# Weight streaming for the dense GEMM units: per-slice loads and their completion semaphores

A Trainium2 kernel in raw Bass, reviewed for correctness before it was run.

## The reference

~~~python
import numpy as np
import jax
import jax.numpy as jnp
def _softmax(x, axis=-1):
    return jax.nn.softmax(x, axis=axis)
def _gelu(x):
    return jax.nn.gelu(x, approximate=True)
def _silu(x):
    return jax.nn.silu(x)
def _sigmoid(x):
    return jax.nn.sigmoid(x)
def _layernorm(x, axis=-1, eps=1e-05):
    m = jnp.mean(x, axis=axis, keepdims=True)
    v = jnp.var(x, axis=axis, keepdims=True)
    return (x - m) / jnp.sqrt(v + eps)
def _scatter_add(tgt, idx, src, axis=0):
    return tgt.at[idx].add(src)
def _segment_sum(src, seg, n):
    return jax.ops.segment_sum(src, seg, n)
kernel_name = 'mk_gnn_resnorm_d2_gnn_r8_ab593d'
def setup_inputs(seed: int=0):
    np.random.seed(seed)
    _w = jnp.asarray
    def _rec_inputs():
        import jax
        import jax.numpy as jnp
        _gk = jax.random.key(seed)
        x = -6.415e-05 + 1 * jax.random.normal(jax.random.fold_in(_gk, 1), (1250, 1024), jnp.float32)
        src = jax.random.randint(jax.random.fold_in(_gk, 2), (20000,), 0, 1250, jnp.int32)
        dst = jax.random.randint(jax.random.fold_in(_gk, 3), (20000,), 0, 1250, jnp.int32)
        _o = jnp.argsort(dst, stable=True)
        src = src[_o]
        dst = dst[_o]
        edge_type_8 = jax.random.randint(jax.random.fold_in(_gk, 12), (20000,), 0, 8, jnp.int32)
        return (x, src, dst, edge_type_8)
    x, src, dst, edge_type_8 = _rec_inputs()
    def _L0_gnn_setup():
        import jax, jax.numpy as jnp
        import numpy as np
        N, D, R, E = (1250, 1024, 8, 10000)
        def _rgcn(x, edge_index, edge_type, weight, root, bias):
            src, dst = (edge_index[0], edge_index[1])
            msgs = x[src]
            out = x @ root + bias
            n = x.shape[0]
            for r in range(weight.shape[0]):
                mask = (edge_type == r).astype(x.dtype)
                sums = jax.ops.segment_sum(msgs * mask[:, None], dst, num_segments=n)
                cnt = jax.ops.segment_sum(mask, dst, num_segments=n)
                mean = sums / jnp.maximum(cnt, 1.0)[:, None]
                out = out + mean @ weight[r]
            return out
        key = jax.random.key(seed)
        ks = jax.random.split(key, 8)
        s = 1.0 / np.sqrt(D)
        x = jax.random.normal(ks[0], (N, D), dtype=jnp.float32)
        edge_index = jax.random.randint(ks[1], (2, E), 0, N, dtype=jnp.int64)
        edge_type = jax.random.randint(ks[2], (E,), 0, R, dtype=jnp.int64)
        weight = jax.random.normal(ks[3], (R, D, D), dtype=jnp.float32) * s
        root = jax.random.normal(ks[4], (D, D), dtype=jnp.float32) * s
        bias = jnp.zeros((D,), dtype=jnp.float32)
        w_gate = jax.random.normal(ks[5], (2 * D, D), dtype=jnp.float32) * (1.0 / np.sqrt(2 * D))
        b_gate = jnp.zeros((D,), dtype=jnp.float32)
        return {'x': x, 'edge_index': edge_index, 'edge_type': edge_type, 'weight': weight, 'root': root, 'bias': bias, 'w_gate': w_gate, 'b_gate': b_gate}
    _L0_gnn_all = _L0_gnn_setup()
    _L0_gnn_in = {k: v for k, v in _L0_gnn_all.items() if k in ('weight', 'root', 'bias', 'w_gate', 'b_gate')}
    del _L0_gnn_all
    def _L1_gnn_setup():
        import jax, jax.numpy as jnp
        import numpy as np
        N_NODES = 1250
        N_EDGES = 20000
        DIM = 1024
        key = jax.random.key(seed)
        k1, k2, k3 = jax.random.split(key, 3)
        x = jax.random.normal(k1, (N_NODES, DIM), dtype=jnp.float32)
        edge_index = jax.random.randint(k2, (2, N_EDGES), 0, N_NODES, dtype=jnp.int64)
        W = jax.random.normal(k3, (DIM, DIM), dtype=jnp.float32) * (1.0 / np.sqrt(DIM))
        b = jnp.zeros((DIM,), dtype=jnp.float32)
        return {'x': x, 'edge_index': edge_index, 'W': W, 'b': b}
    _L1_gnn_all = _L1_gnn_setup()
    _L1_gnn_in = {k: v for k, v in _L1_gnn_all.items() if k in ('W', 'b')}
    del _L1_gnn_all
    return {'x': x, 'src': src, 'dst': dst, 'edge_type_8': edge_type_8, 'L0_gnn_weight': _L0_gnn_in['weight'], 'L0_gnn_root': _L0_gnn_in['root'], 'L0_gnn_bias': _L0_gnn_in['bias'], 'L0_gnn_w_gate': _L0_gnn_in['w_gate'], 'L0_gnn_b_gate': _L0_gnn_in['b_gate'], 'L1_gnn_W': _L1_gnn_in['W'], 'L1_gnn_b': _L1_gnn_in['b']}
def reference(x, src, dst, edge_type_8, L0_gnn_weight, L0_gnn_root, L0_gnn_bias, L0_gnn_w_gate, L0_gnn_b_gate, L1_gnn_W, L1_gnn_b):
    import jax
    import jax.numpy as jnp
    def _L0_gnn_ref(x, edge_index, edge_type, weight, root, bias, w_gate, b_gate):
        import jax, jax.numpy as jnp
        import numpy as np
        N, D, R, E = (1250, 1024, 8, 10000)
        def _rgcn(x, edge_index, edge_type, weight, root, bias):
            src, dst = (edge_index[0], edge_index[1])
            msgs = x[src]
            out = x @ root + bias
            n = x.shape[0]
            for r in range(weight.shape[0]):
                mask = (edge_type == r).astype(x.dtype)
                sums = jax.ops.segment_sum(msgs * mask[:, None], dst, num_segments=n)
                cnt = jax.ops.segment_sum(mask, dst, num_segments=n)
                mean = sums / jnp.maximum(cnt, 1.0)[:, None]
                out = out + mean @ weight[r]
            return out
        u = _rgcn(x, edge_index, edge_type, weight, root, bias)
        z = jnp.concatenate([u, x], axis=1) @ w_gate + b_gate
        h = jnp.tanh(u) * z + x * (1.0 - z)
        return h
    def _L1_gnn_ref(x, edge_index, W, b):
        import jax, jax.numpy as jnp
        import numpy as np
        N_NODES = 1250
        N_EDGES = 20000
        DIM = 1024
        n = x.shape[0]
        loops = jnp.arange(n, dtype=edge_index.dtype)
        src = jnp.concatenate([edge_index[0], loops])
        dst = jnp.concatenate([edge_index[1], loops])
        deg = jax.ops.segment_sum(jnp.ones_like(dst, dtype=x.dtype), dst, num_segments=n)
        dinv = jnp.where(deg > 0, jax.lax.rsqrt(deg), jnp.zeros_like(deg))
        norm = dinv[src] * dinv[dst]
        h = x @ W
        msg = h[src] * norm[:, None]
        out = jax.ops.segment_sum(msg, dst, num_segments=n) + b
        return jax.nn.relu(out)
    edge_index = jnp.stack([src, dst])
    x = _layernorm(x + _L0_gnn_ref(x, edge_index, edge_type_8, L0_gnn_weight, L0_gnn_root, L0_gnn_bias, L0_gnn_w_gate, L0_gnn_b_gate), axis=-1)
    x = _layernorm(x + _L1_gnn_ref(x, edge_index, L1_gnn_W, L1_gnn_b), axis=-1)
    return x
_drawn_inputs = setup_inputs
def setup_inputs(seed=0):
    import zlib
    import numpy as np
    out = dict(_drawn_inputs(seed))
    spreads = {'L0_gnn_bias': (0.0, 0.1), 'L0_gnn_b_gate': (0.0, 0.1), 'L1_gnn_b': (0.0, 0.1)}
    factors = {}
    for name, (base, spread) in spreads.items():
        noise = np.random.default_rng([zlib.crc32(name.encode()), seed]).standard_normal(out[name].shape)
        drawn = base * np.exp(spread * noise) if base else spread * noise
        out[name] = jnp.asarray(drawn.astype(out[name].dtype))
    for name, factor in factors.items():
        out[name] = (out[name] * factor).astype(out[name].dtype)
    return out
~~~

## The kernel before

This version passed the check below.

Parts that the change does not touch are left out, as marked.

~~~python
import concourse.bass as bass
from concourse import mybir
from contextlib import ExitStack
F32 = mybir.dt.float32
F32R = mybir.dt.float32r
F16 = mybir.dt.float16
BF16 = mybir.dt.bfloat16
I32 = mybir.dt.int32
I16 = mybir.dt.int16
ALU = mybir.AluOpType
ACT = mybir.ActivationFunctionType
AXIS_X = mybir.AxisListType.X
P = 128
N, D, R, E = 1250, 1024, 8, 20000
NT = (N + P - 1) // P
NPAD = NT * P
LAST = N - (NT - 1) * P
KT = D // P
HW = 512
EPART, ECOL = 125, E // 125
PAIR = 2 * P
OFFSETS_JT = NT - 3
NPAIR = (E + NT * (PAIR - 1)) // PAIR
ETILES = 2 * NPAIR
NKEY = NT * R
FAR = 1 << 20
RING = 8
EPS = 1e-5
UNITS_Y = 2 * R
TILES_BODY = 2 * NT
SUBSTEPS = 2 * TILES_BODY
YROWS = R * NPAD
NCOL = NPAD // 2
HIGH_CELL = 1 << 16
EXACT = 256
AHEAD = 2
SETUP_STEP = 128
COUNT_FROM, COUNT_TO = 133, 213
RUN0_FROM, RUN0_TO = 226, 311
RUN1_FROM, RUN1_TO = 325, 396
TURN_STEP = 398
SUMS0_STEP, SUMS1_STEP = 220, 320
STEPS_ALL = SUBSTEPS * (UNITS_Y + 4) // 2
# ... lines 44 to 47 left out
COUNT_PAIRS = spread(COUNT_FROM, COUNT_TO)
# ... lines 49 to 57 left out
def gnn_resnorm_kernel(nc, x, src, dst, edge_type, w_rel, w_root, b_root, w_gate, b_gate, w_gcn, b_gcn, out):
    def dram(name, shape, dt=F32):
        return nc.dram_tensor(name, shape, dt, kind="Internal").ap()
    y_d = dram("y", ((UNITS_Y + 4) * NPAD, HW))
    agg_d = dram("agg", (NPAD, HW))
    x1_d = dram("x1", (NPAD, D))
# ... lines 64 to 69 left out
    with ctx:
        KB = 1024
# ... lines 72 to 88 left out
        XHI = place("XHI", [P, KT * NPAD], F32R, "xt_hi")
        XLO = place("XLO", [P, KT * NPAD], F32R, "xt_lo")
        WHI = place("WHI", [P, 2 * KT * HW], F32R, "w_hi")
        WLO = place("WLO", [P, 2 * KT * HW], F32R, "w_lo")
        WORK = place("WORK", [P, 7 * D], F32, "work")
        SPHI = place("SPHI", [P, 2 * D], F32R, "split_hi")
        SPLO = place("SPLO", [P, 2 * D], F32R, "split_lo")
        STAGE = place("STAGE", [P, 2, HW], F32, "stage")
        ONEHOT = place("ONEHOT", [P, 2, 2, P], F32R, "onehot")
        xhi = XHI[:, :].rearrange("p (k n) -> p k n", k=KT)
        xlo = XLO[:, :].rearrange("p (k n) -> p k n", k=KT)
        GCN = 2 * KT * HW
        gcn_hi = XHI[:, 0:GCN].rearrange("p (k n) -> p k n", k=KT)
        gcn_lo = XLO[:, 0:GCN].rearrange("p (k n) -> p k n", k=KT)
        UT = GCN
        ut_hi, ut_lo = XHI[:, UT:UT + D], XLO[:, UT:UT + D]
        sp0_hi, sp0_lo = SPHI[:, 0:D], SPLO[:, 0:D]
        BIAS_GATE = place("BIAS_GATE", [P, D], F32, "xt_lo", (UT + D) * 4)
        BIAS_GCN = place("BIAS_GCN", [P, D], F32, "xt_hi", 4 * NPAD * 4)
        wraw = place("WRAW", [P, 2 * KT * HW], F32, "w_lo")[:, :].rearrange("p (b k n) -> p b k n", b=2, k=KT)
        gcn_raw = place("GCNRAW", [P, GCN], F32, "xt_lo")[:, :].rearrange("p (k n) -> p k n", k=KT)
        whi = WHI[:, :].rearrange("p (b k n) -> p b k n", b=2, k=KT)
# ... lines 111 to 115 left out
        HST_HI = place("HST_HI", [P, D], F32R, "stage")
        HST_LO = place("HST_LO", [P, D], F32R, "xt_hi", (UT + D) * 4)
        CIN = [place("CIN0", [P, NPAD], I16, "raw_w"), place("CIN1", [P, NPAD], I16, "stage")]
        U = WORK[:, 0:NT * HW].rearrange("p (g n) -> p g n", g=NT)
        COUNT = WORK[:, 0:NT * NPAD // 2].bitcast(I16).rearrange("p (g n) -> p g n", g=NT)
        RAW2 = place("RAW2", [P, 2, HW], F32, "raw_w")
        RAW3 = place("RAW3", [P, 2, HW], F32, "early")
        raw = [WORK[:, 5 * D + r * HW:5 * D + (r + 1) * HW] for r in range(4)] + [RAW2[:, 0, :], RAW2[:, 1, :], RAW3[:, 0, :], RAW3[:, 1, :]]
        ROWS = len(raw)
        XIN = WORK[:, 5 * D:7 * D].rearrange("p (r n) -> p r n", r=2)
        ROOT = WORK[:, 6 * D:7 * D]
        USUM = place("USUM", [P, D], F32, "raw_w")[:, :]
        SUMS = place("SUMS", [P, HW], F32, "onehot")[:, :]
        XROWS = place("XROWS", [P, D], F32, "records")[:, :]
        TANH_MAIN = place("TANH", [P, D], F32, "early")[:, :]
        TANH_SECOND = place("TANH1", [P, D], F32, "stage")[:, :]
        GATE = [place("GATE", [P, D], F32, "split_hi", 4 * D)[:, :], WORK[:, 0:D]]
        TANH_ODD = WORK[:, D:2 * D]
        X1 = [place("X1", [P, D], F32, "split_lo", 4 * D)[:, :], WORK[:, 5 * D:6 * D]]
        HLAST = place("HLAST", [P, 2, D], F32R, "work")
        res = [WORK[:, (2 + b) * D:(3 + b) * D] for b in range(2)]
        result = [WORK[:, (5 + b) * D:(6 + b) * D] for b in range(2)]
        CHUNK = 16
        KEYHOT = place("KEYHOT", [P, 2, CHUNK, NKEY], F16, "split_hi")
        LOCHOT = place("LOCHOT", [P, 2, CHUNK, P], F16, "split_lo")
        DSTHOT = place("DSTHOT", [P, 4, NCOL], BF16, "split_hi")
        SRCHOT = place("SRCHOT", [P, 4, P], BF16, "split_hi", 4 * NCOL * 2)
        TALLY = place("TALLY", [P, 2, NCOL], I32, "split_lo")
        WORTH = place("WORTH", [P, ETILES], F32, "raw_w")
        PADREC = place("PADREC", [P, ETILES, 4], I32, "split_hi")
        MEMB = WORK[0:EPART, 0:NT * ECOL].rearrange("p (g c) -> p g c", g=NT)
        SCAN = [WORK[0:EPART, (1 + b) * NT * ECOL:(2 + b) * NT * ECOL].rearrange("p (g c) -> p g c", g=NT) for b in range(2)]
        def temp(n, dt=F32):
            return WORK[0:EPART, NT * ECOL + n * ECOL:NT * ECOL + (n + 1) * ECOL].bitcast(dt)
        T_SRC, T_DST, T_TYPE, T_LOC, T_GRP, T_GRPF = temp(0, I32), temp(1, I32), temp(2, I32), temp(3, I32), temp(4, I32), temp(5)
        T_LOCF = temp(6)
        O_POS = temp(0)
        O_POSI, O_LANE, O_TILE = temp(1, I32), temp(2, I32), temp(3, I32)
        EARLIER = WORK[0:EPART, 3 * NT * ECOL:3 * NT * ECOL + EPART]
        ONES = WORK[0:EPART, 3 * NT * ECOL + P:3 * NT * ECOL + 2 * P]
        KEY = place("KEY", [EPART, ECOL], F32, "onehot")
        REC = place("REC", [P, ETILES, 4], I32, "records")
        RREC = place("RREC", [P, 2, RING, 4], I32, "records", 20 * ETILES)
        W_EDGE = place("W_EDGE", [P, ETILES], F32, "records", 16 * ETILES)
        IOTA = small("IOTA", [P, P], F16)
        IDX = small("IDX", [P, 2, RING], I32)
        WGOT = small("WGOT", [P, 2, RING], F32)
        IDENT = small("IDENT", [P, P], F32)
        GROUP = small("GROUP", [1, NPAIR], I32)
        DINV = small("DINV", [P, NT], F32)
        SRC_LOC = place("SRC_LOC", [P, ETILES], F32, "early")
        CELL = place("CELL", [P, ETILES], F32, "early", 4 * ETILES)
        ADDR = place("ADDR", [EPART, ECOL], I32, "early", 8 * ETILES)
        COLS = place("COLS", [P, NCOL], F16, "early", 8 * ETILES + 4 * ECOL)
        INV = place("INV", [P, NKEY], F32, "early", 8 * ETILES + 4 * ECOL + 2 * NCOL)
        T10 = place("T10", [P, 4, NT], F32, "onehot", 768)
        T10I = place("T10I", [P, NT], I32, "onehot", 928)
        DEG = place("DEG", [P, NT], F32, "onehot", 1792)
        DEG_MAX = small("DEG_MAX", [P, 1], F32)
        LARGE = small("LARGE", [1, 1], I32)
        STATS = small("STATS", [P, 2, 6], F32)
        MV = small("MV", [P, 2], F32)
        VAR = small("VAR", [P, 1], F32)
        RSTD = small("RSTD", [P, 1], F32)
        MINUS_HALF = small("MINUS_HALF", [P, NT], F32)
        assert base <= nc.sbuf_usable_end, (base, nc.sbuf_usable_end)
        PAIRSUM = place("PAIRSUM", [1, 2, NPAIR], F32, "onehot", 1024)
        PG = ctx.enter_context(nc.psum_tensor("PG", [P, 4, HW], F32))
        PM = ctx.enter_context(nc.psum_tensor("PM", [P, 4, HW], F32))
        def sem(name):
            return ctx.enter_context(nc.semaphore(name))
        x_in = [sem(f"x_in{b}") for b in range(2)]
        x_turned = sem("x_turned")
        x_hi = sem("x_hi")
        x_split = sem("x_split")
        w0_in = [sem(f"w0_in{k}") for k in range(KT)]
        w_in = [sem(f"w_in{b}") for b in range(2)]
        w_hi = sem("w_hi")
        w_split = sem("w_split")
        gemm_done = sem("gemm_done")
        evac_done = sem("evac_done")
        y_out = [sem(f"y_out{b}") for b in range(2)]
        edges_in = sem("edges_in")
        consts = sem("consts")
        rows_total = sem("rows_total")
        offsets = sem("offsets")
        pos_ready = sem("pos_ready")
        pad_set = sem("pad_set")
        pad_out = sem("pad_out")
        idx_set = sem("idx_set")
        w_ready = sem("w_ready")
        scattered = [sem(f"scattered{b}") for b in range(2)]
        sorted_in = sem("sorted_in")
        chunk_ready = sem("chunk_ready")
        chunk_done = sem("chunk_done")
        inv_ready = sem("inv_ready")
        inv_out = sem("inv_out")
        w_got = [sem(f"w_got{b}") for b in range(2)]
        deg_ready = sem("deg_ready")
        dinv_ready = sem("dinv_ready")
        hot_ready = sem("hot_ready")
        cells_done = sem("cells_done")
        deg_max_ready = sem("deg_max_ready")
        deg_max_turned = sem("deg_max_turned")
        large_ready = sem("large_ready")
        cells_taken = sem("cells_taken")
        cells_added = sem("cells_added")
# ... lines 223 to 265 left out
        res_in = [sem(f"res_in{b}") for b in range(2)]
        bias1_in = sem("bias1_in")
        out_ready = sem("out_ready")
        out_done = [sem(f"out_done{b}") for b in range(2)]
        passed_pool = sem("passed_pool")
        passed_dve = sem("passed_dve")
        dve_chain = sem("dve_chain")
        pool_chain = sem("pool_chain")
        block = ctx.enter_context(nc.Block())
        def tanh_of(t):
            if t == 1:
                return TANH_SECOND
            return TANH_ODD if t % 2 else TANH_MAIN
        def u_parts(t):
            return (ut_hi, ut_lo) if t == 1 else (sp0_hi, sp0_lo)
        def x1_parts(t):
            return (sp0_hi, sp0_lo) if t == NT - 2 else (ut_hi, ut_lo)
        def z_bank(t):
            return 2 if t == 1 else 0
        def h_bank(t):
            return 0 if t == NT - 2 else 2
        def counts_of(d, b):
            if d == 0:
                return SPHI[:, 0:NPAD], SPLO[:, 0:NPAD]
            return XHI[:, b * NPAD:(b + 1) * NPAD], XLO[:, b * NPAD:(b + 1) * NPAD]
        def after(eng, s, value):
            if not (isinstance(value, int) and value <= 0):
                eng.wait_ge(s, value)
        @block.sync
        def _(sp):
            def load_w(raw, b, weight, h):
                for c in range(2):
                    rows = weight[c * (D // 2):(c + 1) * (D // 2), h * HW:(h + 1) * HW]
                    sp.dma_start(raw[:, c * (KT // 2):(c + 1) * (KT // 2), :],
                                 rows.rearrange("(k p) n -> p k n", p=P)).then_inc(w_in[b], 16)
            def load_unit(n, b, weight, h):
                sp.wait_ge(gemm_done, (n - 1) * NT)
                load_w(wraw[:, b, :, :], b, weight, h)
            def load_x(t):
                if t >= 2:
                    sp.wait_ge(x_turned, 2 * (t - 1))
                rows = min(P, N - t * P)
                sp.dma_start(XIN[0:rows, t % 2, :], x[t * P:t * P + rows, :]).then_inc(x_in[t % 2], 16)
            def first_unit(k):
                sp.dma_start(wraw[:, 0, k, :], w_rel[0][k * P:(k + 1) * P, 0:HW]).then_inc(w0_in[k], 16)
            load_x(0)
            load_x(1)
            for k in range(KT):
                first_unit(k)
            for temp_i, a in ((T_SRC, src), (T_DST, dst), (T_TYPE, edge_type)):
                sp.dma_start(temp_i, a.rearrange("(p c) -> p c", p=EPART)).then_inc(edges_in, 16)
            load_x(2)
            load_x(3)
            load_w(wraw[:, 1, :, :], 1, w_rel[1], 0)
            for t in range(4, NT):
                load_x(t)
            for h in range(2):
                for i in range(1 - h, R // 2):
                    for b in range(2):
                        weight = w_rel[bass.ds(2 * i + b, 1), :, :].rearrange("a p n -> (a p) n")
                        load_unit(2 * i + (b + h * R), b, weight, h)
            for n, (weight, h) in enumerate([(w_root, 0), (w_root, 1), (w_gate[D:2 * D], 0), (w_gate[D:2 * D], 1),
                                             (w_gate[0:D], 0)]):
                load_unit(UNITS_Y + n, n % 2, weight, h)
            root_d, gate_d = (y_d[u * NPAD:(u + 2) * NPAD, :].rearrange("(h n) c -> n h c", h=2) for u in (UNITS_Y, UNITS_Y + 2))
            def load_root(t):
                sp.dma_start(ROOT.rearrange("p (h n) -> p h n", h=2), root_d[bass.ds(t * P, P), :, :]).then_inc(u_in, 16)
            def load_u(t):
                after(sp, u_ready, t)
                sp.dma_start(SUMS, agg_d[bass.ds(t * P, P), :]).then_inc(u_in, 16)
                load_root(t)
            def load_gate(t):
                if t == 1:
                    sp.wait_ge(u_ready, 2)
                after(sp, mixed, t - 1)
                sp.dma_start(GATE[t % 2].rearrange("p (h n) -> p h n", h=2), gate_d[bass.ds(t * P, P), :, :]).then_inc(gate_in[t % 2], 16)
            def load_rows(t):
                after(sp, mixed, t)
                rows = min(P, N - t * P)
                sp.dma_start(XROWS[0:rows, :], x[t * P:t * P + rows, :]).then_inc(rows_in, 16)
            for b in range(2):
                sp.wait_ge(y_out[b], 16 * (UNITS_Y + 2) * NT // 2)
            sp.wait_ge(agg_out, 16)
            sp.wait_ge(msg_split, 2 * ETILES - (ROWS - 4))
            load_root(0)
            sp.wait_ge(msg_split, 2 * ETILES - (ROWS - 6))
            sp.dma_start(USUM[:, 0:HW], agg_d[0:P, :]).then_inc(sums0_in, 16)
            load_u(1)
            sp.wait_ge(gemm_done, (UNITS_Y + 4) * NT)
            for k in range(KT):
                sp.dma_start(wraw[:, 1, k, :], w_gate[k * P:(k + 1) * P, HW:D]).then_inc(w0_in[k], 16)
            load_u(2)
            sp.dma_start(BIAS_GATE[:, :], b_gate.partition_broadcast(P)).then_inc(bias_gate_in, 16)
            for b in range(2):
                sp.wait_ge(y_out[b], 16 * (UNITS_Y + 4) * NT // 2)
            load_gate(0)
            load_rows(0)
            load_gate(1)
            load_u(3)
            for t in range(1, NT):
                if t + 1 < NT:
                    load_gate(t + 1)
                load_rows(t)
                if t + 3 < NT:
                    load_u(t + 3)
            def load_c(d, b):
                after(sp, c_split, d - 1)
                sp.dma_start(CIN[b][:, :], count_d[:, bass.ds(d * NPAD, NPAD)]).then_inc(c_in[b], 16)
            def load_res(d, b):
                after(sp, out_ready, d - 1)
                sp.dma_start(res[b], x1_d[bass.ds(d * P, P), :]).then_inc(res_in[b], 16)
            sp.wait_ge(tanh_done, NT)
            load_c(0, 0)
            sp.wait_ge(z_done, NT)
            for s in range(KT):
                sp.wait_ge(h_out, 32 * (s + 1))
                sp.dma_start(hhi[:, s, :].bitcast(F32), hhi_d[s * P:(s + 1) * P, :]).then_inc(h_in[s], 16)
                sp.dma_start(hlo[:, s, :].bitcast(F32), hlo_d[s * P:(s + 1) * P, :]).then_inc(h_in[s], 16)
            load_c(1, 1)
            for b in range(2):
                sp.wait_ge(x1_out[b], 16 * NT // 2)
# ... lines 387 to 395 left out
        def _(pool):
# ... lines 397 to 451 left out
            IDX_BASE = 2 * 2 * turns
# ... lines 453 to 471 left out
            for i in range(1, turns_w):
                for b in range(2):
                    weight_half(i, b, False)
            for b in range(2):
                pool.wait_ge(w_got[b], 16 * RING * turns_w)
                nc.gpsimd.tensor_copy(W_EDGE[:, (turns_w - 1) * 2 * RING + b * RING:(turns_w - 1) * 2 * RING + (b + 1) * RING],
                                      WGOT[:, b, :]).then_inc(w_ready, 1)
            pool.wait_ge(cells_added, NPAIR + AHEAD)
            pool.dma_start(count_d, COUNT.rearrange("p g n -> p (g n)")).then_inc(count_out, 16)
            def bias_into_sums(run):
                pool.dma_start(U[:, 0, :], b_root[run * HW:(run + 1) * HW].partition_broadcast(P)).then_inc(bias_in, 16)
            pool.wait_ge(count_out, 16)
            bias_into_sums(0)
            for run in range(2):
                for b in range(2):
                    pool.wait_ge(y_out[b], 16 * R * NT // 2 * (run + 1))
                pool.wait_ge(work_clear, run + 1)
                for tile in range(ETILES):
                    after(pool, msg_split, tile + run * ETILES - (ROWS - 1))
                    pool.sem_inc(passed_pool, 1)
                    pool.indirect_dma_start(
                        out=raw[tile % ROWS], out_offset=None, in_=y_d[0:(run + 1) * YROWS, :],
                        in_offset=bass.IndirectOffsetOnAxis(ap=REC[:, tile, 0:1], axis=0),
                        bounds_check=(run + 1) * YROWS - 1, oob_is_err=False).then_inc(got[tile % ROWS], 16)
                if run == 0:
                    pool.wait_ge(pair_added, NPAIR + AHEAD)
                    pool.dma_start(agg_d[0:NPAD, :].rearrange("(g p) n -> p g n", p=P), U).then_inc(agg_out, 16)
                    pool.wait_ge(agg_out, 16)
                    bias_into_sums(1)
            pool.wait_ge(gemm_done, (UNITS_Y + 4) * NT)
            pool.wait_ge(w0_in[KT - 1], 32)
            for h in range(2):
                for c in range(2):
                    rows = w_gcn[c * (D // 2):(c + 1) * (D // 2), h * HW:(h + 1) * HW]
                    pool.dma_start(gcn_raw[:, c * (KT // 2):(c + 1) * (KT // 2), h * HW:(h + 1) * HW],
                                   rows.rearrange("(k p) n -> p k n", p=P)).then_inc(gcn_in[2 * h + c], 16)
            def gcn_low(h, k):
                pool.wait_ge(gcn_high_done, h * KT + k + 1)
                cols = slice(h * HW, (h + 1) * HW)
                nc.gpsimd.tensor_tensor(gcn_lo[:, k, cols], gcn_raw[:, k, cols], gcn_hi[:, k, cols].bitcast(F32),
                                        ALU.subtract).then_inc(gcn_split, 1)
            def rstd(t):
                pool.wait_ge(var_ready, t + 1)
                nc.gpsimd.tensor_tensor(RSTD[:, :], VAR[:, :], MINUS_HALF[:, 0:1], ALU.pow).then_inc(rstd_ready, 1)
            for k in range(KT // 2):
                gcn_low(0, k)
            rstd(0)
            for k in range(KT // 2, KT):
                gcn_low(0, k)
            for k in range(KT):
                gcn_low(1, k)
            for t in range(1, 2 * NT):
                rstd(t)
            pool.wait_ge(count_out, 16)
            pool.wait_ge(agg_out, 16)
        @block.tensor
        def _(pe):
            def turn_x(t):
                pe.wait_ge(x_in[t % 2], 16 * (t // 2 + 1))
                if t == 0:
                    pe.wait_ge(consts, 1)
                for half in range(2):
# ... lines 534 to 538 left out
                    last.then_inc(x_turned, 1)
            def gemm(i, jt, b, first_unit=False):
                j, t = jt // NT, jt % NT
                q = i * TILES_BODY + jt
                bank = jt % 4
                if b == 0:
                    if t == 0 and not first_unit:
                        pe.wait_ge(w_split, i * (2 * KT) + KT * (j + 1))
                    if first_unit:
                        pe.wait_ge(x_split, 2 * (t + 1))
                    after(pe, evac_done, q - 3)
                for k in range(4 * b, 4 * b + 4):
                    if first_unit and t == 0:
                        pe.wait_ge(w_split, k + 1)
                    for n, (lhs, rhs) in enumerate(((xhi, whi), (xhi, wlo), (xlo, whi))):
                        last = pe.matmul(PG[:, bank, :], lhs[:, k, t * P:(t + 1) * P], rhs[:, j % 2, k, :],
                                         start=(k == 0 and n == 0), stop=(k == KT - 1 and n == 2))
                if b == 1:
                    last.then_inc(gemm_done, 1)
            def count_pair(pair, n):
                pe.wait_ge(hot_ready, pair + 1)
# ... lines 560 to 585 left out
            for b in range(2):
                for jt in range(2):
                    gemm(0, jt, b, first_unit=True)
                    if b == 1:
                        turn_x(jt + 2)
            for jt in range(2, TILES_BODY):
                gemm(0, jt, 0, first_unit=jt < NT)
                gemm(0, jt, 1, first_unit=jt < NT)
                if jt + 2 < NT:
                    turn_x(jt + 2)
# ... lines 596 to 624 left out
            def gate(t, h):
                bank = z_bank(t) + h
                pe.wait_ge(u_split, t + 1)
                if t < 2:
                    pe.wait_ge(evac_done, (UNITS_Y + 3) * NT + 6 + bank + 1)
                after(pe, z_read, t if t > 2 else t - 1)
                high, low = u_parts(t)
                for k in range(KT):
                    if t == 0:
                        pe.wait_ge(w_split, (UNITS_Y + 4 + h) * KT + k + 1)
                    for n, (lhs, rhs) in enumerate(((high, whi), (high, wlo), (low, whi))):
                        last = pe.matmul(PG[:, bank, :], lhs[:, k * P:(k + 1) * P], rhs[:, h, k, :],
# ... lines 637 to 741 left out
            for i in range(1, NT // 2):
                for b in range(2):
                    if 2 * i + b < NT - 1:
                        conv(2 * i + b, b, False)
            conv_by_halves(NT - 1, 1)
        @block.scalar
        def _(act):
            def x_high(t):
                for half in range(2):
                    g = 2 * t + half
                    act.wait_ge(x_turned, g + 1)
                    nc.scalar.activation(xhi[:, 4 * half:4 * half + 4, t * P:(t + 1) * P],
                                         PM[:, g % 4, :].rearrange("p (k n) -> p k n", k=4), ACT.Copy).then_inc(x_hi, 1)
            def w_high(k, high, raw):
                nc.scalar.activation(high[:, k, :], raw[:, k, :], ACT.Copy).then_inc(w_hi, 1)
            def evac(i, jt):
                q = i * TILES_BODY + jt
                b = jt % 2
                act.wait_ge(gemm_done, q + 1)
                after(act, y_out[b], i * (16 * NT) + 16 * (jt // 2))
                nc.scalar.activation(STAGE[:, b, :], PG[:, jt % 4, :], ACT.Copy).then_inc(evac_done, 1)
            def store_y(i, jt):
                q = i * TILES_BODY + jt
                b = jt % 2
                act.wait_ge(evac_done, q + 1)
                act.dma_start(y_d[bass.ds(q * P, P), :], STAGE[:, b, :]).then_inc(y_out[b], 16)
            def w_high_next(i, jt):
                j, k = jt // NT, jt % NT - 1
                b = (j + 1) % 2
                if 0 <= k < KT:
                    if k == 0:
                        act.wait_ge(w_in[b], i * 32 + 32)
                    w_high(k, whi[:, b, :, :], wraw[:, b, :, :])
            def msg_high(pair, n, run):
                for e in range(2):
                    act.wait_ge(got[(2 * n + e) % ROWS], pair * 4 + (run * NPAIR * 4 + 16 - 4 * (n % 4)))
                    if e == 0:
                        act.wait_ge(pair_done, pair + (run * NPAIR - 1 + AHEAD))
                    act.wait_ge(w_ready, 2 * (ETILES // (2 * RING)))
                    nc.scalar.activation(sp_hi[:, n % 2, e, :], raw[(2 * n + e) % ROWS], ACT.Copy,
                                         scale=W_EDGE[:, bass.ds(pair * 2 + e, 1)]).then_inc(msg_hi, 1)
            def take_counts(pair, n):
                act.wait_ge(cells_done, pair + (1 + AHEAD))
                act.wait_ge(cells_added, pair + (AHEAD - 1))
                nc.scalar.activation(TALLY[:, n % 2, :].rearrange("p (h n) -> p h n", h=2),
                                     PM[:, 2 * (n % 2):2 * (n % 2) + 2, 0:NCOL // 2], ACT.Copy).then_inc(cells_taken, 1)
            def steps(start, end, pairs={}, run=None):
                for s in range(start, end):
                    if run is not None:
                        for pair in pairs.get(s, ()):
                            msg_high(pair, pair, run)
                    if s % 2 == 0:
                        i, jt = (s // 2 - 1) // TILES_BODY, (s // 2 - 1) % TILES_BODY
                        evac(i, jt)
                        w_high_next(i, jt)
                        store_y(i, jt)
                    if run is None:
                        for pair in pairs.get(s, ()):
                            take_counts(pair, pair)
            act.sem_inc(cells_taken, AHEAD)
            x_high(0)
            for k in range(KT):
                if k == 2:
                    x_high(1)
                act.wait_ge(w0_in[k], 16)
                w_high(k, whi[:, 0, :, :], wraw[:, 0, :, :])
            for jt in range(TILES_BODY - 1):
                evac(0, jt)
                store_y(0, jt)
                if jt + 2 < NT:
                    x_high(jt + 2)
                w_high_next(0, jt)
            steps(SUBSTEPS, RUN0_FROM, COUNT_PAIRS)
            steps(RUN0_FROM, RUN1_FROM, RUN0_PAIRS, 0)
            steps(RUN1_FROM, TURN_STEP, RUN1_PAIRS, 1)
            def gate_high():
                for k in range(KT):
                    act.wait_ge(w0_in[k], 32)
                    w_high(k, whi[:, 1, :, :], wraw[:, 1, :, :])
            def gcn_high(h):
                cols = slice(h * HW, (h + 1) * HW)
                for k in range(KT):
                    act.wait_ge(gcn_in[2 * h + k // (KT // 2)], 16)
                    nc.scalar.activation(gcn_hi[:, k, cols], gcn_raw[:, k, cols], ACT.Copy).then_inc(gcn_high_done, 1)
            def u_high(t):
                act.wait_ge(u_turned, t + 1)
                if t == 1:
                    act.wait_ge(gemm_done, (UNITS_Y + 4) * NT)
                else:
                    after(act, z_done, t if t > 2 else t - 1)
                for half in range(2):
                    nc.scalar.activation(u_parts(t)[0][:, half * HW:(half + 1) * HW], PM[:, half, :], ACT.Copy).then_inc(u_hi, 1)
            def tanh_u(t):
                act.wait_ge(u_ready, t + 1)
                if t not in (1, 3):
                    after(act, mixed, t - 1)
                nc.scalar.activation(tanh_of(t), USUM, ACT.Tanh).then_inc(tanh_done, 1)
            def h_high(t, d0, d1):
                act.wait_ge(h_done, t + 1)
                act.wait_ge(dinv_ready, 1)
                for half, d_ap in ((0, d0), (1, d1)):
                    nc.scalar.activation(d_ap, PG[:, h_bank(t) + half, :], ACT.Copy, scale=DINV[:, bass.ds(t, 1)]).then_inc(h_hi, 1)
            def x1_high(t):
                act.wait_ge(x1_turned, t + 1)
                if t == 0:
                    act.wait_ge(z_done, 2)
                elif t == NT - 2:
                    act.wait_ge(z_done, NT)
# ... lines 850 to 865 left out
            steps(TURN_STEP, STEPS_ALL)
            evac(UNITS_Y // 2 + 1, TILES_BODY - 1)
            store_y(UNITS_Y // 2 + 1, TILES_BODY - 1)
            u_high(1)
            for b in range(2):
                act.wait_ge(y_out[b], 16 * (UNITS_Y + 4) * NT // 2)
            tanh_u(1)
            gate_high()
# ... lines 874 to 893 left out
            for b in range(2):
                act.wait_ge(x1_out[b], 16 * NT // 2)
            def store(d, b, rows):
                act.wait_ge(out_ready, d + 1)
                if rows == P:
                    act.dma_start(out[bass.ds(d * P, P), :], result[b]).then_inc(out_done[b], 16)
                else:
                    act.dma_start(out[d * P:N, :], result[b][0:rows, :]).then_inc(out_done[b], 16)
            for i in range(0, NT // 2 - 1):
                for b in range(2):
# ... lines 904 to 909 left out
        def _(dve):
            chain = Chain(dve, dve_chain)
            link = chain.link
            V = nc.vector
            def x_low(t):
                for half in range(2):
# ... lines 916 to 919 left out
                    V.tensor_tensor(dst_ap, PM[:, g % 4, :].rearrange("p (k n) -> p k n", k=4), hi_ap,
                                    ALU.subtract).then_inc(x_split, 1)
            def w_low(m, k, high, low, raw):
                dve.wait_ge(w_hi, m + 1)
                V.tensor_tensor(low[:, k, :], raw[:, k, :], high[:, k, :].bitcast(F32), ALU.subtract).then_inc(w_split, 1)
            def w_low_next(i, jt):
                j, k = jt // NT, jt % NT - 1
                b = (j + 1) % 2
                if 0 <= k < KT:
                    w_low(i * (2 * KT) + (KT * (j + 1) + k), k, whi[:, b, :, :], wlo[:, b, :, :], wraw[:, b, :, :])
            def edge_fields():
                dve.wait_ge(edges_in, 48)
# ... lines 932 to 949 left out
            SCANS = (ECOL - 1).bit_length()
            PREFIX = SCAN[(SCANS - 1) % 2]
# ... lines 952 to 1012 left out
            def inverse_counts():
                dve.wait_ge(chunk_done, ECOL // CHUNK)
                link(V.tensor_scalar(INV[:, :], PM[:, 3, 0:NKEY], 1.0, None, ALU.max))
                V.reciprocal(INV[:, :], INV[:, :]).then_inc(inv_ready, 1)
                link(V.tensor_reduce(DEG[:, :], PM[:, 3, 0:NKEY].rearrange("p (g r) -> p g r", g=NT), AXIS_X, ALU.add))
                V.tensor_scalar(DEG[:, :], DEG[:, :], 1.0, None, ALU.add).then_inc(deg_ready, 1)
            def count_setup():
                dve.wait_ge(deg_ready, 1)
                V.tensor_reduce(DEG_MAX[:, :], DEG[:, :], AXIS_X, ALU.max).then_inc(deg_max_ready, 1)
                dve.wait_ge(sorted_in, 16)
                t_loc = WORK[:, 0:ETILES].bitcast(I32)
# ... lines 1024 to 1055 left out
            def msg_low(pair, n, run):
# ... lines 1057 to 1059 left out
                for e in range(2):
                    dve.wait_ge(msg_hi, pair * 2 + (2 * run * NPAIR + e + 1))
                    V.scalar_tensor_tensor(sp_lo[:, n % 2, e, :], raw[(2 * n + e) % ROWS], W_EDGE[:, bass.ds(pair * 2 + e, 1)],
                                           sp_hi[:, n % 2, e, :].bitcast(F32), ALU.mult, ALU.subtract).then_inc(msg_split, 1)
            def msg_add(pair, n, run):
# ... lines 1065 to 1082 left out
            for k in range(KT):
                if k == 2:
                    x_low(1)
                w_low(k, k, whi[:, 0, :, :], wlo[:, 0, :, :], wraw[:, 0, :, :])
            for jt in range(TILES_BODY):
                if jt + 2 < NT:
# ... lines 1089 to 1105 left out
            dve.wait_ge(count_out, 16)
            for row in raw:
                V.memset(row, 0.0)
            start_sums(0)
            steps(SUMS0_STEP, RUN0_FROM)
            dve.wait_ge(dinv_ready, 1)
            dve.wait_ge(deg_max_turned, 1)
            link(V.tensor_reduce(DEG_MAX[0:1, :], PM[0:1, 3, 0:P], AXIS_X, ALU.max))
            V.tensor_scalar(LARGE[:, :], DEG_MAX[0:1, :], float(EXACT), None, ALU.is_gt).then_inc(large_ready, 1)
            steps(RUN0_FROM, SUMS1_STEP, RUN0_PAIRS, lambda pair, n: msg_low(pair, n, 0), lambda pair, n: msg_add(pair, n, 0))
# ... lines 1116 to 1120 left out
            def gate_low():
                for k in range(KT):
                    w_low((UNITS_Y + 5) * KT + k, k, whi[:, 1, :, :], wlo[:, 1, :, :], wraw[:, 1, :, :])
            def make_u(t):
                dve.wait_ge(u_in, t * 32 + 16)
# ... lines 1126 to 1238 left out
            def finish(d, b):
# ... lines 1240 to 1250 left out
                dve.wait_ge(res_in[b], (d - b) * 8 + 16)
                link(V.scalar_tensor_tensor(y, y, 0.0, res[b], ALU.max, ALU.add))
                norm(y, out_ready, d + NT)
            def finish_halves(d, b):
# ... lines 1255 to 1257 left out
                for h in range(2):
                    half = y[:, h * HW:(h + 1) * HW]
                    dve.wait_ge(conv_done, d + h + 1)
                    link(V.scalar_tensor_tensor(half, PG[:, 2 * b + h, :], DINV[:, d:d + 1], BIAS_GCN[:, h * HW:(h + 1) * HW],
                                                ALU.mult, ALU.add))
                    link(V.scalar_tensor_tensor(half, half, 0.0, res[b][:, h * HW:(h + 1) * HW], ALU.max, ALU.add))
                    last = V.bn_stats(STATS[:, h, :], half)
                link(last)
# ... lines 1266 to 1282 left out
_INS = ['x', 'src', 'dst', 'edge_type_8', 'L0_gnn_weight', 'L0_gnn_root', 'L0_gnn_bias', 'L0_gnn_w_gate', 'L0_gnn_b_gate',
        'L1_gnn_W', 'L1_gnn_b']
_OUTS = [((N, D), 'float32')]
def kernel(**inputs):
# ... lines 1287 to 1292 left out
    for name in _INS:
        a = _np.ascontiguousarray(inputs[name])
        arrays[f"in_{name}_dram"] = a
        args.append(nc.dram_tensor(f"in_{name}_dram", a.shape, _mybir.dt.from_np(a.dtype), kind="ExternalInput").ap())
    for i, (shape, dtype) in enumerate(_OUTS):
        dt = _mybir.dt.from_np(_np.dtype(dtype))
        args.append(nc.dram_tensor(f"out_{i}_dram", shape, dt, kind="ExternalOutput").ap())
# ... lines 1300 to 1303 left out
~~~

## The change

Every GEMM unit's 1024×512 weight block now arrives as eight 128-row slices, each counted on its own semaphore `w_in[k]`, instead of two half-block transfers on a per-buffer semaphore. ScalarE can round slice `k` as soon as that slice lands. The loads are paced against `gemm_done` so that the traffic spreads over the previous unit. One helper, `load_slice`, replaces the separate first-unit path, and the start-up loads of x are interleaved with the slices of unit 1.

~~~diff
--- before.py
+++ after.py
@@ -187,10 +187,9 @@
         x_in = [sem(f"x_in{b}") for b in range(2)]
         x_turned = sem("x_turned")
         x_hi = sem("x_hi")
         x_split = sem("x_split")
-        w0_in = [sem(f"w0_in{k}") for k in range(KT)]
-        w_in = [sem(f"w_in{b}") for b in range(2)]
+        w_in = [sem(f"w_in{k}") for k in range(KT)]
         w_hi = sem("w_hi")
         w_split = sem("w_split")
         gemm_done = sem("gemm_done")
         evac_done = sem("evac_done")
@@ -292,34 +291,31 @@
             if not (isinstance(value, int) and value <= 0):
                 eng.wait_ge(s, value)
         @block.sync
         def _(sp):
-            def load_w(raw, b, weight, h):
-                for c in range(2):
-                    rows = weight[c * (D // 2):(c + 1) * (D // 2), h * HW:(h + 1) * HW]
-                    sp.dma_start(raw[:, c * (KT // 2):(c + 1) * (KT // 2), :],
-                                 rows.rearrange("(k p) n -> p k n", p=P)).then_inc(w_in[b], 16)
+            def load_slice(b, k, weight, h):
+                sp.dma_start(wraw[:, b, k, :], weight[k * P:(k + 1) * P, h * HW:(h + 1) * HW]).then_inc(w_in[k], 16)
             def load_unit(n, b, weight, h):
-                sp.wait_ge(gemm_done, (n - 1) * NT)
-                load_w(wraw[:, b, :, :], b, weight, h)
+                for k in range(KT):
+                    sp.wait_ge(gemm_done, (n - 1) * NT + max(0, k - 1))
+                    load_slice(b, k, weight, h)
             def load_x(t):
                 if t >= 2:
                     sp.wait_ge(x_turned, 2 * (t - 1))
                 rows = min(P, N - t * P)
                 sp.dma_start(XIN[0:rows, t % 2, :], x[t * P:t * P + rows, :]).then_inc(x_in[t % 2], 16)
-            def first_unit(k):
-                sp.dma_start(wraw[:, 0, k, :], w_rel[0][k * P:(k + 1) * P, 0:HW]).then_inc(w0_in[k], 16)
             load_x(0)
             load_x(1)
             for k in range(KT):
-                first_unit(k)
+                load_slice(0, k, w_rel[0], 0)
             for temp_i, a in ((T_SRC, src), (T_DST, dst), (T_TYPE, edge_type)):
                 sp.dma_start(temp_i, a.rearrange("(p c) -> p c", p=EPART)).then_inc(edges_in, 16)
             load_x(2)
             load_x(3)
-            load_w(wraw[:, 1, :, :], 1, w_rel[1], 0)
-            for t in range(4, NT):
-                load_x(t)
+            for k in range(KT):
+                load_slice(1, k, w_rel[1], 0)
+                if 1 <= k < NT - 3:
+                    load_x(3 + k)
             for h in range(2):
                 for i in range(1 - h, R // 2):
                     for b in range(2):
                         weight = w_rel[bass.ds(2 * i + b, 1), :, :].rearrange("a p n -> (a p) n")
@@ -352,9 +348,9 @@
             sp.dma_start(USUM[:, 0:HW], agg_d[0:P, :]).then_inc(sums0_in, 16)
             load_u(1)
             sp.wait_ge(gemm_done, (UNITS_Y + 4) * NT)
             for k in range(KT):
-                sp.dma_start(wraw[:, 1, k, :], w_gate[k * P:(k + 1) * P, HW:D]).then_inc(w0_in[k], 16)
+                sp.dma_start(wraw[:, 1, k, :], w_gate[k * P:(k + 1) * P, HW:D]).then_inc(w_in[k], 16)
             load_u(2)
             sp.dma_start(BIAS_GATE[:, :], b_gate.partition_broadcast(P)).then_inc(bias_gate_in, 16)
             for b in range(2):
                 sp.wait_ge(y_out[b], 16 * (UNITS_Y + 4) * NT // 2)
@@ -498,9 +494,9 @@
                     pool.dma_start(agg_d[0:NPAD, :].rearrange("(g p) n -> p g n", p=P), U).then_inc(agg_out, 16)
                     pool.wait_ge(agg_out, 16)
                     bias_into_sums(1)
             pool.wait_ge(gemm_done, (UNITS_Y + 4) * NT)
-            pool.wait_ge(w0_in[KT - 1], 32)
+            pool.wait_ge(w_in[KT - 1], 16 * (UNITS_Y + 6))
             for h in range(2):
                 for c in range(2):
                     rows = w_gcn[c * (D // 2):(c + 1) * (D // 2), h * HW:(h + 1) * HW]
                     pool.dma_start(gcn_raw[:, c * (KT // 2):(c + 1) * (KT // 2), h * HW:(h + 1) * HW],
@@ -768,10 +764,9 @@
             def w_high_next(i, jt):
                 j, k = jt // NT, jt % NT - 1
                 b = (j + 1) % 2
                 if 0 <= k < KT:
-                    if k == 0:
-                        act.wait_ge(w_in[b], i * 32 + 32)
+                    act.wait_ge(w_in[k], 16 * (2 * i + j + 2))
                     w_high(k, whi[:, b, :, :], wraw[:, b, :, :])
             def msg_high(pair, n, run):
                 for e in range(2):
                     act.wait_ge(got[(2 * n + e) % ROWS], pair * 4 + (run * NPAIR * 4 + 16 - 4 * (n % 4)))
@@ -802,9 +797,9 @@
             x_high(0)
             for k in range(KT):
                 if k == 2:
                     x_high(1)
-                act.wait_ge(w0_in[k], 16)
+                act.wait_ge(w_in[k], 16)
                 w_high(k, whi[:, 0, :, :], wraw[:, 0, :, :])
             for jt in range(TILES_BODY - 1):
                 evac(0, jt)
                 store_y(0, jt)
@@ -815,9 +810,9 @@
             steps(RUN0_FROM, RUN1_FROM, RUN0_PAIRS, 0)
             steps(RUN1_FROM, TURN_STEP, RUN1_PAIRS, 1)
             def gate_high():
                 for k in range(KT):
-                    act.wait_ge(w0_in[k], 32)
+                    act.wait_ge(w_in[k], 16 * (UNITS_Y + 6))
                     w_high(k, whi[:, 1, :, :], wraw[:, 1, :, :])
             def gcn_high(h):
                 cols = slice(h * HW, (h + 1) * HW)
                 for k in range(KT):
~~~

## The check

The check is the build for the chip, then a run in the instruction-level simulator with its race detector on. The run must end, and the outputs must be finite and agree with the reference within bounds. The ways it can end:

A. it passes
B. a data race: two accesses to the same memory (SBUF, PSUM or DRAM) that nothing orders, a PSUM bank conflict among them
C. a semaphore race: a wait that different increments can meet, or an increment or clear that is not ordered with a wait and can change what the wait sees
D. deadlock or hang: instructions wait on each other for ever, whether the build finds the cycle, the simulator stops, or the run times out
E. NaN or inf turns up in an output or on the way
F. wrong values: finite, but they differ from the reference by more than the check allows
G. a read of memory that was never written or still holds another tile's data, or an access out of bounds
H. the build refuses the kernel: no space, an operand or instruction that the hardware rules do not allow, or a check of the builder such as low-precision accumulation
I. the chip stops the program with an error

## The review, before the run

**Counts.** Units 0 to 20 each add 16 to every `w_in[k]`, and the second half of `w_gate` is the 22nd increment.
- `w_high_next` prepares unit 2i+j+1 and waits for `16 * (2 * i + j + 2)`, which is 16·(unit+1). Its last call is i=9, jt=18, so unit 20, k=7, value 336.
- `gate_high` and the pool wait for `16 * (UNITS_Y + 6)` = 352 = 22·16. The totals are right.

**Weight buffers.** `wraw` shares its bytes with `WLO`. Slice k of unit n overwrites the low part of unit n-2. `gemm_done >= (n - 1) * NT + max(0, k - 1)` covers all readers of unit n-2. The chain `w_in` → `w_hi` → `w_low` → `w_split` → gemm is unchanged. Safe.

**Deadlock.** Slice 7 of unit n is issued at (n-1)·10+6. ACT needs it after evacuating tile 8, at (n-1)·10+9. Unit 1's slice 7 follows `load_x(9)`, which needs `turn_x(7)`, which PE issues after `gemm(0, 5)`. That gemm needs only early evacuations and x tiles. SP is now held until `gemm_done` 196, before the turn at step 398. No cycle found.

**One semaphore, several generations.** `w_in[k]` now serves both buffers, so the transfer of unit n must not be issued until unit n-1's transfer on that semaphore is known to have landed or the wait for it has passed.

Steady state, n ≥ 2:
- For k ≥ 2 the load needs at least one gemm of unit n-1. That gemm waited for all of that unit's `w_split`, so every earlier wait has passed.
- For k = 0, 1 the load needs the last gemm of unit n-2. That gemm waited for `evac_done >= q - 3`, so tile 5 was evacuated. ACT issues `w_high_next` for k ≤ 3 before it. Ordered.

Start-up:
- Unit 0's slices are issued with no wait. Unit 1's slices 0 and 1 are issued right after `load_x(3)`, whose wait is `x_turned >= 4`.
- That value means only `turn_x(0)` and `turn_x(1)`. These precede the first gemm: ACT does `x_high(1)` before `w_high(2)`, and `gemm(0, 0, 0)` needs `w_split` 4. They depend on x loads alone.
- Nothing therefore orders `load_slice(1, 0, ...)` or `load_slice(1, 1, ...)` after unit 0's slice on the same semaphore has landed, or after ACT's `act.wait_ge(w_in[k], 16)`.
- Both transfers can be in flight, and either one's increments can satisfy the 16. Being on the same SP queue does not help: the Trainium skill's DMA page says completion is not FIFO per issuing engine, and that two transfers sharing a semaphore can satisfy a wait early.
- From k = 2 the preceding `load_x(4)` needs `x_turned >= 6`. That is `turn_x(2)`, after all eight of unit 0's splits, so those slices are ordered.
- The old code kept `w0_in[k]` apart from `w_in[1]`, so this overlap was harmless.

Tail:
- The `w_gate` second-half loop waits only for `gemm_done` 200, without the k-1 term. That wait guarantees ACT's 336 waits for k ≤ 3.
- `u_ready` may cover more, depending on code not shown. ACT's slice-7 wait comes at step 398, so k = 7 looks open too.

Probable timing hides both: slices 0 and 1 should land before the second x tile is transposed. A detector that follows ordering rather than timing should still report the start-up pair.

**Shapes, numerics.** `load_slice` moves the same rows and columns as `load_w` did; dtypes and arithmetic do not change. Fewer semaphores are allocated.

Least trust: the two `load_slice(1, k, w_rel[1], 0)` transfers ahead of `load_x(4)`.

A 22%, B 4%, C 68%, D 2%, E 0.5%, F 1.5%, G 1%, H 0.5%, I 0.5%.

Forecast: C.

## The result

The version failed with a semaphore race.

~~~text
SemaphoreRace: SP (I-129) increments semaphore 105:w_in0 from 16 to 32 and is not ordered after Activation (I-12814)'s wait for it >= 16, which can be met by SP (I-114) (incremented it to 16) and also by this update: on hardware the wait may pass after either.
~~~

## The repair

A later version passed the same check. Against the failing version:

~~~diff
--- before.py
+++ after.py
@@ -182,19 +182,19 @@
         PAIRSUM = place("PAIRSUM", [1, 2, NPAIR], F32, "onehot", 1024)
         PG = ctx.enter_context(nc.psum_tensor("PG", [P, 4, HW], F32))
         PM = ctx.enter_context(nc.psum_tensor("PM", [P, 4, HW], F32))
         def sem(name):
             return ctx.enter_context(nc.semaphore(name))
         x_in = [sem(f"x_in{b}") for b in range(2)]
         x_turned = sem("x_turned")
         x_hi = sem("x_hi")
         x_split = sem("x_split")
-        w_in = [sem(f"w_in{k}") for k in range(KT)]
+        w_in = [[sem(f"w_in{b}_{k}") for k in range(KT)] for b in range(2)]
         w_hi = sem("w_hi")
         w_split = sem("w_split")
         gemm_done = sem("gemm_done")
         evac_done = sem("evac_done")
         y_out = [sem(f"y_out{b}") for b in range(2)]
         edges_in = sem("edges_in")
         consts = sem("consts")
         rows_total = sem("rows_total")
         offsets = sem("offsets")
@@ -287,19 +287,19 @@
             if d == 0:
                 return SPHI[:, 0:NPAD], SPLO[:, 0:NPAD]
             return XHI[:, b * NPAD:(b + 1) * NPAD], XLO[:, b * NPAD:(b + 1) * NPAD]
         def after(eng, s, value):
             if not (isinstance(value, int) and value <= 0):
                 eng.wait_ge(s, value)
         @block.sync
         def _(sp):
             def load_slice(b, k, weight, h):
-                sp.dma_start(wraw[:, b, k, :], weight[k * P:(k + 1) * P, h * HW:(h + 1) * HW]).then_inc(w_in[k], 16)
+                sp.dma_start(wraw[:, b, k, :], weight[k * P:(k + 1) * P, h * HW:(h + 1) * HW]).then_inc(w_in[b][k], 16)
             def load_unit(n, b, weight, h):
                 for k in range(KT):
                     sp.wait_ge(gemm_done, (n - 1) * NT + max(0, k - 1))
                     load_slice(b, k, weight, h)
             def load_x(t):
                 if t >= 2:
                     sp.wait_ge(x_turned, 2 * (t - 1))
                 rows = min(P, N - t * P)
                 sp.dma_start(XIN[0:rows, t % 2, :], x[t * P:t * P + rows, :]).then_inc(x_in[t % 2], 16)
@@ -343,19 +343,19 @@
                 sp.wait_ge(y_out[b], 16 * (UNITS_Y + 2) * NT // 2)
             sp.wait_ge(agg_out, 16)
             sp.wait_ge(msg_split, 2 * ETILES - (ROWS - 4))
             load_root(0)
             sp.wait_ge(msg_split, 2 * ETILES - (ROWS - 6))
             sp.dma_start(USUM[:, 0:HW], agg_d[0:P, :]).then_inc(sums0_in, 16)
             load_u(1)
             sp.wait_ge(gemm_done, (UNITS_Y + 4) * NT)
             for k in range(KT):
-                sp.dma_start(wraw[:, 1, k, :], w_gate[k * P:(k + 1) * P, HW:D]).then_inc(w_in[k], 16)
+                sp.dma_start(wraw[:, 1, k, :], w_gate[k * P:(k + 1) * P, HW:D]).then_inc(w_in[1][k], 16)
             load_u(2)
             sp.dma_start(BIAS_GATE[:, :], b_gate.partition_broadcast(P)).then_inc(bias_gate_in, 16)
             for b in range(2):
                 sp.wait_ge(y_out[b], 16 * (UNITS_Y + 4) * NT // 2)
             load_gate(0)
             load_rows(0)
             load_gate(1)
             load_u(3)
             for t in range(1, NT):
@@ -489,19 +489,19 @@
                         out=raw[tile % ROWS], out_offset=None, in_=y_d[0:(run + 1) * YROWS, :],
                         in_offset=bass.IndirectOffsetOnAxis(ap=REC[:, tile, 0:1], axis=0),
                         bounds_check=(run + 1) * YROWS - 1, oob_is_err=False).then_inc(got[tile % ROWS], 16)
                 if run == 0:
                     pool.wait_ge(pair_added, NPAIR + AHEAD)
                     pool.dma_start(agg_d[0:NPAD, :].rearrange("(g p) n -> p g n", p=P), U).then_inc(agg_out, 16)
                     pool.wait_ge(agg_out, 16)
                     bias_into_sums(1)
             pool.wait_ge(gemm_done, (UNITS_Y + 4) * NT)
-            pool.wait_ge(w_in[KT - 1], 16 * (UNITS_Y + 6))
+            pool.wait_ge(w_in[1][KT - 1], 8 * (UNITS_Y + 6))
             for h in range(2):
                 for c in range(2):
                     rows = w_gcn[c * (D // 2):(c + 1) * (D // 2), h * HW:(h + 1) * HW]
                     pool.dma_start(gcn_raw[:, c * (KT // 2):(c + 1) * (KT // 2), h * HW:(h + 1) * HW],
                                    rows.rearrange("(k p) n -> p k n", p=P)).then_inc(gcn_in[2 * h + c], 16)
             def gcn_low(h, k):
                 pool.wait_ge(gcn_high_done, h * KT + k + 1)
                 cols = slice(h * HW, (h + 1) * HW)
                 nc.gpsimd.tensor_tensor(gcn_lo[:, k, cols], gcn_raw[:, k, cols], gcn_hi[:, k, cols].bitcast(F32),
@@ -759,19 +759,19 @@
             def store_y(i, jt):
                 q = i * TILES_BODY + jt
                 b = jt % 2
                 act.wait_ge(evac_done, q + 1)
                 act.dma_start(y_d[bass.ds(q * P, P), :], STAGE[:, b, :]).then_inc(y_out[b], 16)
             def w_high_next(i, jt):
                 j, k = jt // NT, jt % NT - 1
                 b = (j + 1) % 2
                 if 0 <= k < KT:
-                    act.wait_ge(w_in[k], 16 * (2 * i + j + 2))
+                    act.wait_ge(w_in[b][k], 16 * (i + j + 1))
                     w_high(k, whi[:, b, :, :], wraw[:, b, :, :])
             def msg_high(pair, n, run):
                 for e in range(2):
                     act.wait_ge(got[(2 * n + e) % ROWS], pair * 4 + (run * NPAIR * 4 + 16 - 4 * (n % 4)))
                     if e == 0:
                         act.wait_ge(pair_done, pair + (run * NPAIR - 1 + AHEAD))
                     act.wait_ge(w_ready, 2 * (ETILES // (2 * RING)))
                     nc.scalar.activation(sp_hi[:, n % 2, e, :], raw[(2 * n + e) % ROWS], ACT.Copy,
                                          scale=W_EDGE[:, bass.ds(pair * 2 + e, 1)]).then_inc(msg_hi, 1)
@@ -792,32 +792,32 @@
                         store_y(i, jt)
                     if run is None:
                         for pair in pairs.get(s, ()):
                             take_counts(pair, pair)
             act.sem_inc(cells_taken, AHEAD)
             x_high(0)
             for k in range(KT):
                 if k == 2:
                     x_high(1)
-                act.wait_ge(w_in[k], 16)
+                act.wait_ge(w_in[0][k], 16)
                 w_high(k, whi[:, 0, :, :], wraw[:, 0, :, :])
             for jt in range(TILES_BODY - 1):
                 evac(0, jt)
                 store_y(0, jt)
                 if jt + 2 < NT:
                     x_high(jt + 2)
                 w_high_next(0, jt)
             steps(SUBSTEPS, RUN0_FROM, COUNT_PAIRS)
             steps(RUN0_FROM, RUN1_FROM, RUN0_PAIRS, 0)
             steps(RUN1_FROM, TURN_STEP, RUN1_PAIRS, 1)
             def gate_high():
                 for k in range(KT):
-                    act.wait_ge(w_in[k], 16 * (UNITS_Y + 6))
+                    act.wait_ge(w_in[1][k], 8 * (UNITS_Y + 6))
                     w_high(k, whi[:, 1, :, :], wraw[:, 1, :, :])
             def gcn_high(h):
                 cols = slice(h * HW, (h + 1) * HW)
                 for k in range(KT):
                     act.wait_ge(gcn_in[2 * h + k // (KT // 2)], 16)
                     nc.scalar.activation(gcn_hi[:, k, cols], gcn_raw[:, k, cols], ACT.Copy).then_inc(gcn_high_done, 1)
             def u_high(t):
                 act.wait_ge(u_turned, t + 1)
                 if t == 1:
~~~

## Which parts matter

Each of these was run through the same check:

- the repair without its part at lines 498 to 498 (from `pool.wait_ge(w_in[KT - 1], 16 * (UNITS_Y + 6))`) of the failing version: was refused by the build ("IndexError: list index out of range /   line 1295, in kernel: gnn_resnorm_kernel(nc, *args) /   line 391, in gnn_resnorm_kernel: @block.gpsimd")

## Why

**The fault.** The change puts all weight transfers for slice `k`, into both halves of `wraw`, on one semaphore: `w_in = [sem(f"w_in{k}") for k in range(KT)]`. At start-up two of these transfers are issued with nothing between them that waits for the first one's consumer.

SP's program runs:
- eight times `load_slice(0, k, w_rel[0], 0)`;
- three edge loads;
- `load_x(2)` and `load_x(3)`, each one wait and one DMA;
- `load_slice(1, 0, w_rel[1], 0)`.

From the first of these to the last is 8 + 3 + 4 = 15 instructions. That matches the distance from I-114 to I-129. I-114 is therefore unit 0's slice 0, raising `w_in0` from 0 to 16, and I-129 is unit 1's slice 0, raising it from 16 to 32. The Activation wait is `act.wait_ge(w_in[k], 16)` at k = 0 in ScalarE's first weight loop.

**Why nothing orders them.** SP's only blocks between the two issues are `sp.wait_ge(x_turned, 2 * (t - 1))` for t = 2 and t = 3. The larger asks for 4, which `turn_x(0)` and `turn_x(1)` supply. In the lines shown, those turns need x tiles and `consts`, and no weight.

So I-129 can be issued before ScalarE has passed its wait for 16, and even before I-114 has finished. Either transfer's increments can then meet the wait, which is what the message says.

**How far it reaches.** `load_slice(1, 1, ...)` also precedes `load_x(4)`, so by the same reasoning `w_in1` is exposed. No message names it.

From k = 2 on the order holds. `load_x(4)` waits for `x_turned` 6, so for `turn_x(2)`. PE reaches that only after `gemm(0, 0, 1)` has waited for `w_split` 8, by which point all eight waits for 16 have passed.

**The repair.** Two edits remove the reported pair:
- the nested declaration `w_in = [[sem(f"w_in{b}_{k}") for k in range(KT)] for b in range(2)]`;
- `.then_inc(w_in[b][k], 16)` in `load_slice`.

Unit 1 now increments `w_in[1][0]`, which the wait for unit 0 does not read. On any one semaphore the previous transfer is now unit n-2's. The wait `(n - 1) * NT + max(0, k - 1)` proves unit n-2's gemms finished, and those gemms waited for all of that unit's `w_split`. This is a cure, because real ordering now stands behind each reuse.

The remaining edits re-index and re-count:
- `16 * (i + j + 1)` counts loads per buffer. For j = 0 it is unit 2i+1, number i+1 on buffer 1. For j = 1 it is unit 2i+2, number i+2 on buffer 0.
- `8 * (UNITS_Y + 6)` = 176 = 11·16. Buffer 1 receives units 1, 3, …, 19 and then the second half of `w_gate`.

The one part run separately, leaving out the pool's wait, was refused with `IndexError: list index out of range`. The old `w_in[KT - 1]` indexes a list that now has two entries. That shows the line must follow the declaration; it does not show that the line held the race.

The `gemm_done` pacing in `load_unit` and the interleaved `load_x(3 + k)` stay in the passing version, so neither had to go.

**Not settled.** The message names one pair. In the failing version the `w_gate` second-half loads came one unit after unit 20 on the same semaphores. Whether their wait on `gemm_done` 200, with the left-out code, covered slices 4 to 7 is not shown. The repair makes it moot, since the previous user of `w_in[1][k]` is unit 19, whose gemms that wait covers.

## On a chip

It could do harm. The Trainium skill's DMA page says each participating engine posts its own +1, that completion is not FIFO per issuing engine, and that two in-flight DMAs sharing a semaphore were seen on trn2 to let a wait pass with part of the data still stale. ScalarE could then round part of unit 0's slice 0 before it has landed. Whether the timing here would ever allow it is not run.

## The review in hindsight

The forecast and the named place were right. The deciding step was asking what `x_turned >= 4` proves: "That value means only `turn_x(0)` and `turn_x(1)`." The review followed that to the conclusion that nothing orders `load_slice(1, 0, ...)` after ScalarE's wait for 16. It also separated slices 0 and 1 from slices 2 to 7 by the `x_turned >= 6` wait of `load_x(4)`. It did not let matching totals (16·22 = 352) or shared queue order stand in for ordering.

There is one small imprecision. It says the first two turns "depend on x loads alone", but `turn_x(0)` also has `pe.wait_ge(consts, 1)`. The tool's report agrees that this wait supplies no order with the weight wait. The review's doubt about slice 7 in the tail is neither confirmed nor refuted, because the message names only the start-up pair.

## What to carry to other kernels

When several semaphores are merged into one with a running count, correct totals are not enough. For each increment, find the wait that proves the earlier increments have landed, or that every wait on the previous value has already passed. Check the prologue separately from the steady state: here the `gemm_done` waits ordered the loop, while the first transfers into the two buffers had no such wait. Issue order on one DMA queue does not supply it, so give each buffer that can be in flight its own semaphore, and still check what orders each reuse of it.
